# A change to a kernel

A Trainium2 kernel in raw Bass. Each change is traced through the code before it is run; then its result is given, and at the end why.

## The inputs

From the reference program:

~~~python
kernel_name = 'mk_adj_preln_d1_adj_r2_1b1718'
_drawn_inputs = setup_inputs
def setup_inputs(seed: int=0):
    np.random.seed(seed)
    _w = jnp.asarray
    def _rec_inputs():
        import jax
        import jax.numpy as jnp
        _gk = jax.random.key(seed)
        x = -0.0001538 + 1 * jax.random.normal(jax.random.fold_in(_gk, 1), (128, 128, 384), jnp.float32)
        _a = jax.random.bernoulli(jax.random.fold_in(_gk, 2), 0.125, (128, 128, 128))
        _a = jnp.logical_or(_a, jnp.swapaxes(_a, -1, -2))
        _a = jnp.logical_or(_a, jnp.eye(128, dtype=bool))
        adj = _a
        return (x, adj)
    x, adj = _rec_inputs()
    def _L0_gnn_setup():
        import jax, jax.numpy as jnp
        import numpy as np
        B, S, H = (4, 1024, 384)
        NUM_HEADS = 6
        HEAD_SIZE = H // NUM_HEADS
        NEG = -9000000000000000.0
        def _heads(x):
            b, s, _ = x.shape
            return x.reshape(b, s, NUM_HEADS, HEAD_SIZE).transpose(0, 2, 1, 3)
        key = jax.random.key(seed)
        ks = jax.random.split(key, 10)
        seq_inputs = jax.random.normal(ks[0], (B, S, H), dtype=jnp.float32)
        gm = jax.random.randint(ks[1], (B, S, S), 0, 2) > 0
        graph_mask = gm | jnp.eye(S, dtype=bool)[None]
        sc = 1.0 / np.sqrt(H)
        Wq = jax.random.normal(ks[2], (H, H), dtype=jnp.float32) * sc
        bq = jnp.zeros((H,), dtype=jnp.float32)
        Wk = jax.random.normal(ks[3], (H, H), dtype=jnp.float32) * sc
        bk = jnp.zeros((H,), dtype=jnp.float32)
        Wv = jax.random.normal(ks[4], (H, H), dtype=jnp.float32) * sc
        bv = jnp.zeros((H,), dtype=jnp.float32)
        Wf = jax.random.normal(ks[5], (H, H), dtype=jnp.float32) * sc
        bf = jnp.zeros((H,), dtype=jnp.float32)
        return {'seq_inputs': seq_inputs, 'Wq': Wq, 'bq': bq, 'Wk': Wk, 'bk': bk, 'Wv': Wv, 'bv': bv, 'Wf': Wf, 'bf': bf, 'graph_mask': graph_mask}
    _L0_gnn_all = _L0_gnn_setup()
    _L0_gnn_in = {k: v for k, v in _L0_gnn_all.items() if k in ('Wq', 'bq', 'Wk', 'bk', 'Wv', 'bv', 'Wf', 'bf')}
    del _L0_gnn_all
    return {'x': x, 'adj': adj, 'L0_gnn_Wq': _L0_gnn_in['Wq'], 'L0_gnn_bq': _L0_gnn_in['bq'], 'L0_gnn_Wk': _L0_gnn_in['Wk'], 'L0_gnn_bk': _L0_gnn_in['bk'], 'L0_gnn_Wv': _L0_gnn_in['Wv'], 'L0_gnn_bv': _L0_gnn_in['bv'], 'L0_gnn_Wf': _L0_gnn_in['Wf'], 'L0_gnn_bf': _L0_gnn_in['bf']}
def setup_inputs(seed=0):
    import zlib
    import numpy as np
    out = dict(_drawn_inputs(seed))
    spreads = {'L0_gnn_bq': (0.0, 0.8),
     'L0_gnn_bk': (0.0, 0.8),
     'L0_gnn_bv': (0.0, 0.1),
     'L0_gnn_bf': (0.0, 0.1)}
    factors = {}
    for name, (base, spread) in spreads.items():
        noise = np.random.default_rng([zlib.crc32(name.encode()), seed]).standard_normal(out[name].shape)
        drawn = base * np.exp(spread * noise) if base else spread * noise
        out[name] = jnp.asarray(drawn.astype(out[name].dtype))
    for name, factor in factors.items():
        out[name] = (out[name] * factor).astype(out[name].dtype)
    return out
~~~

## The kernel

This version passes the check below. Parts that the changes do not touch are left out, as marked.

~~~python
from contextlib import ExitStack
import concourse.bass as bass
from concourse import mybir
F32 = mybir.dt.float32
F16 = mybir.dt.float16
I32 = mybir.dt.int32
U8 = mybir.dt.uint8
ALU = mybir.AluOpType
ACT = mybir.ActivationFunctionType
AX = mybir.AxisListType
GRAPHS, NODES, FEAT = 128, 128, 384
HEADS, HEAD = 6, 64
PAIRS = HEADS // 2
KT = FEAT // 128
GROUP = 4
COLS = GROUP * NODES
DUOS = GRAPHS // 2
RING = 4
NEG = -9000000000000000.0
EPS = 1e-5
SCALE = 1.0 / HEAD ** 0.5
LOAD, STATS, NORM, TURN, AHEAD, VALUES = 7, 6, 5, 4, 2, 1
CONTEXT, LATE = 2, 3
EXPONENT = 0x7F800000
TOP = 16.0
TINY = 2.0 ** -100
FIRST, LOOP_END = 4, 56
ENDING = DUOS - 2
def graph_attention(nc, x, adj, Wq, bq, Wk, bk, Wv, bv, Wf, bf, out):
    ctx = ExitStack()
    with ctx:
        def sb(name, shape, dt=F32):
            return ctx.enter_context(nc.sbuf_tensor(name, shape, dt))
        def ps(name, shape):
            return ctx.enter_context(nc.psum_tensor(name, shape, F32))
        def sem(name):
            return ctx.enter_context(nc.semaphore(name))
        w_raw = {n: sb(f"w_raw_{n}", [128, KT, FEAT]) for n in "qkvf"}
        w_hi = {n: sb(f"w_hi_{n}", [128, KT, FEAT], F16) for n in "qkvf"}
        w_lo = {n: sb(f"w_lo_{n}", [128, KT, FEAT], F16) for n in "qkvf"}
        qk_bias = sb("qk_bias", [128, 2, PAIRS])
        bv_col = sb("bv_col", [128, KT])
        bv_wide = sb("bv_wide", [128, KT, 128])
        bf_rows = sb("bf_rows", [128, FEAT])
        out_bias = sb("out_bias", [128, FEAT])
        largest = sb("largest", [128, 4])
        largest_bias = sb("largest_bias", [128, 2])
        overall = sb("overall", [4, 1])
        bounded = sb("bounded", [4, 1])
        power = sb("power", [4, 1])
        diagonal = sb("diagonal", [4, 4])
        inverse = sb("inverse", [128, 4])
        w_scale = sb("w_scale", [128, 4])
        step_of = sb("step_of", [128, 4])
        unscale = sb("unscale", [128, 2])
        ident = sb("ident", [128, 128])
        ones = sb("ones", [128, 128])
# ... lines 58 to 85 left out
        y = sb("y", [128, 2, FEAT])
        ps_s = ps("ps_s", [128, 2, 2, 512])
        ps_qk = [ps(f"ps_qk{i}", [128, COLS]) for i in range(2)]
        ps_m = ps("ps_m", [128, 2, 512])
        w_loaded = {n: sem(f"w_loaded_{n}") for n in "qkvf"}
        b_loaded = sem("b_loaded")
        bv_loaded = sem("bv_loaded")
        bf_loaded = sem("bf_loaded")
        w_hi_ready = sem("w_hi_ready")
        w_lo_ready = sem("w_lo_ready")
        scale_step = sem("scale_step")
        largest_ready = sem("largest_ready")
        largest_ps = sem("largest_ps")
        diagonal_ready = sem("diagonal_ready")
        power_ps = sem("power_ps")
        scale_ready = sem("scale_ready")
        unscale_ready = sem("unscale_ready")
        pool_const = sem("pool_const")
        bv_ready = sem("bv_ready")
        ob_ps = sem("ob_ps")
        ob_ready = sem("ob_ready")
        x_loaded = [sem(f"x_loaded{r}") for r in range(RING)]
        xr_loaded = [sem(f"xr_loaded{r}") for r in range(RING)]
        adj_loaded = [sem(f"adj_loaded{p}") for p in range(2)]
        bn_done = sem("bn_done")
# ... lines 111 to 120 left out
        v_ps = sem("v_ps")
        v_hi_ready = sem("v_hi_ready")
        v_ready = sem("v_ready")
# ... lines 124 to 140 left out
        def valid(u):
            return not isinstance(u, int) or 0 <= u < DUOS
        def wait(eng, semaphore, value):
            if not isinstance(value, int) or value > 0:
                eng.wait_ge(semaphore, value)
        def slots(eng, slot, weights=lambda t: None):
            for t in range(-LOAD, FIRST):
                weights(t)
# ... lines 149 to 154 left out
        TILE = [(0, 0), (1, 0), (1, 1), (0, 1), (1, 2), (0, 2)]
# ... lines 156 to 158 left out
        block = ctx.enter_context(nc.Block())
        @block.sync
        def _(sp):
            def load_weight(n, w):
                sp.dma_start(w_raw[n][:, :, :], w.rearrange("(k p) n -> p k n", p=128)).then_inc(w_loaded[n], 16)
            def weights(t):
                column = lambda b: b.rearrange("(k p) -> p k", p=128)
                if t == 1 - LOAD:
                    load_weight("q", Wq)
                    load_weight("k", Wk)
                if t == 2 - LOAD:
                    load_weight("v", Wv)
                    load_weight("f", Wf)
                    with nc.allow_non_contiguous_dma(reason="bias vectors, once"):
                        sp.dma_start(bv_col[:, :], column(bv)).then_inc(bv_loaded, 16)
                        for i, b in enumerate((bq, bk)):
                            sp.dma_start(qk_bias[:, i, :], column(b)).then_inc(b_loaded, 16)
                    sp.dma_start(bf_rows[:, :], bf.rearrange("(a n) -> a n", a=1).to_broadcast([128, FEAT])
                                 ).then_inc(bf_loaded, 16)
            def slot(t, k):
                static = isinstance(t, int)
                if valid(t + LOAD):
                    u, r = t + LOAD, (k + LOAD) % RING
                    if static and t < FIRST:
                        wait(sp, h_ready, u - RING + 1)
                    else:
                        wait(sp, h_lo_ready, t + TURN + 1)
                    sp.dma_start(x_in[:, r, :, :], x_rows[:, bass.ds(2 * u, 2), :]).then_inc(x_loaded[r], 16)
                def store_first():
                    if valid(t - LATE):
                        wait(sp, y_ready, 2 * (t - LATE) + 1)
                        sp.dma_start(out_rows[:, bass.ds(2 * (t - LATE), 1), :].rearrange("n g f -> n (g f)"),
                                     x_res[:, (k - LATE) % RING, 0, :] if static and t - LATE >= ENDING else y[:, 0, :]
                                     ).then_inc(stored[0], 16)
                def turn_h():
                    if valid(t + TURN):
                        u, b = t + TURN, (k + TURN) % 2
                        if static:
                            wait(sp, h_lo_ready, u + 1)
                            wait(sp, v_ps, 2 * t + 2)
                            wait(sp, qk_ps, 3 * t + 6 if t >= 0 else 0)
                        sp.dma_start_transpose(ht[:, ((k + TURN) % RING) // 2, (k + TURN) % 2, :, :].rearrange("p a (g n) -> p (a g) n", g=2),
                                               h_parts[:, b, :, :].rearrange("p a n -> p (a n)")).then_inc(h_turned[b], 16)
                def load_residual():
                    if valid(t):
                        if not static or t >= FIRST:
                            wait(sp, parts_lo, 2 * t - 1)
                        sp.dma_start(x_res[:, k, :, :], x_rows[:, bass.ds(2 * t, 2), :]).then_inc(xr_loaded[k], 16)
                def turn_first():
                    if valid(t - 1):
                        if static:
                            wait(sp, parts_lo, 2 * t - 1)
                        sp.dma_start_transpose(pt[:, (k - 1) % 2, 0, :, :], parts[:, (k - 1) % 2, 0, :, :].rearrange("p a n -> p (a n)")
                                               ).then_inc(turned[(k - 1) % 2][0], 16)
                def store_second():
                    if valid(t - LATE):
                        wait(sp, y_ready, 2 * (t - LATE) + 2)
                        sp.dma_start(out_rows[:, bass.ds(2 * (t - LATE) + 1, 1), :].rearrange("n g f -> n (g f)"),
                                     x_res[:, (k - LATE) % RING, 1, :] if static and t - LATE >= ENDING else y[:, 1, :]
                                     ).then_inc(stored[1], 16)
                def turn_second():
                    if valid(t - 1):
                        if static:
                            wait(sp, parts_lo, 2 * t)
                        sp.dma_start_transpose(pt[:, (k - 1) % 2, 1, :, :], parts[:, (k - 1) % 2, 1, :, :].rearrange("p a n -> p (a n)")
                                               ).then_inc(turned[(k - 1) % 2][1], 16)
# ... lines 225 to 231 left out
                    store_first()
                    turn_h()
                    load_residual()
                    turn_first()
                    store_second()
                    turn_second()
                if k % 2 == 0 and valid(t + 2) and (not static or t >= -2):
                    at = 1 - k // 2
                    wait(sp, mask_ready, t)
                    sp.dma_start(adj_in[:, at, :, :], adj_rows[:, bass.ds(2 * t + GROUP, GROUP), :]
                                 ).then_inc(adj_loaded[at], 16)
            slots(sp, slot, weights)
            for i in range(2):
                sp.wait_ge(stored[i], 16 * DUOS)
        @block.tensor
        def _(pe):
            mm = nc.tensor.matmul
            def split_product(psum, parts_a, parts_b, inc):
                todo = [(a, b, i) for i in range(KT) for a, b in ((0, 0), (0, 1), (1, 0))]
                for n, (a, b, i) in enumerate(todo):
                    last = mm(psum, parts_a[a](i), parts_b[b](i), start=n == 0, stop=n == len(todo) - 1)
                last.then_inc(*inc)
            def output_bias():
                pe.wait_ge(bv_ready, 1)
                pe.wait_ge(w_loaded["f"], 16)
                for i in range(KT):
                    last = mm(ps_s[:, 0, 0, 0:FEAT], bv_wide[:, i, :], w_raw["f"][:, i, :], start=i == 0, stop=i == KT - 1)
                last.then_inc(ob_ps, 1)
            def weights(t):
                if t == -4:
                    pe.wait_ge(largest_ready, 1)
                    nc.tensor.transpose(ps_s[0:4, 0, 1, 0:128], largest[:, :], ident[:, :]).then_inc(largest_ps, 1)
                if t == -3:
                    pe.wait_ge(diagonal_ready, 1)
                    mm(ps_s[:, 0, 1, 128:132], ones[0:4, :], diagonal[:, :], start=True, stop=True).then_inc(power_ps, 1)
                    output_bias()
            pe.wait_ge(pool_const, 6)
            def slot(t, k):
                static = isinstance(t, int)
                def qk_tile(i):
                    if not valid(t + AHEAD):
                        return
                    tile = 3 * (k % 2) + i
                    wn, pair = "qk"[TILE[tile][0]], TILE[tile][1]
                    group, at = 1 - k // 2, slice(pair * 128, (pair + 1) * 128)
                    if k % 2 == 0 and i == 0:
                        for b in range(2):
                            wait(pe, h_turned[b], 8 * (t + AHEAD) + 16)
                    if static and t == -AHEAD and i < 2:
                        wait(pe, w_lo_ready, 1 + i)
                    wait(pe, qk_out, 3 * (t + AHEAD) + i - 1)
                    split_product(ps_qk[(k + i) % 2].rearrange("p (d n) -> p d n", d=2),
                                  [lambda i: w_hi[wn][:, i, at], lambda i: w_lo[wn][:, i, at]],
                                  [lambda i: ht[:, group, :, i, :], lambda i: ht[:, group, :, KT + i, :]], (qk_ps, 1))
                def values(i):
                    u = t + VALUES
                    if not valid(u):
                        return
                    ku = (k + VALUES) % RING
                    if i == 0:
                        wait(pe, ct_lo_ready, t - 2)
                        if static and u == 0:
                            wait(pe, w_lo_ready, 3)
                    else:
                        wait(pe, y_ready, 2 * (t - LATE) + 1)
                    at = slice(i * NODES, (i + 1) * NODES)
                    split_product(ps_m[:, i, 0:FEAT],
                                  [lambda n: ht[:, ku // 2, ku % 2, n, at], lambda n: ht[:, ku // 2, ku % 2, KT + n, at]],
                                  [lambda n: w_hi["v"][:, n, :], lambda n: w_lo["v"][:, n, :]], (v_ps, 1))
                def projection(i):
                    u = t - LATE
                    if not valid(u):
                        return
                    to, b = ps_m[:, 1 - i, 0:FEAT], (k - LATE) % 2
                    if static and u >= ENDING:
                        to = ps_s[:, i, 0, 0:FEAT] if u == ENDING else ps_qk[i][:, 0:FEAT]
                        wait(pe, ct_lo_ready, 2 * u - ENDING + 1 + i)
                    elif i == 0:
                        wait(pe, ct_lo_ready, u + 1)
                        if static and u == 0:
                            wait(pe, w_lo_ready, 4)
                    elif valid(t + VALUES):
                        wait(pe, v_ready, 2 * (t + VALUES) + 1)
                    split_product(to, [lambda n: ct_hi[:, b, i, n, :], lambda n: ct_lo[:, b, i, n, :]],
                                  [lambda n: w_hi["f"][:, n, :], lambda n: w_lo["f"][:, n, :]], (proj_ps, 1))
# ... lines 317 to 371 left out
                if static and t > DUOS:
                    context(0, t - 2, (k - 2) % RING)
                    projection(0)
                    context(1, t - 2, (k - 2) % RING)
                    projection(1)
                    return
                qk_tile(0)
                qk_tile(1)
                projection(0)
                values(0)
                qk_tile(2)
                values(1)
                projection(1)
# ... lines 385 to 387 left out
                context(1, t - CONTEXT, (k - CONTEXT) % RING)
                context(0, t - CONTEXT, (k - CONTEXT) % RING)
            slots(pe, slot, weights)
        @block.scalar
        def _(act):
            activation = nc.scalar.activation
            def upper_weights():
                act.wait_ge(scale_ready, 1)
                for n in "qkvf":
                    i = "qkvf".index(n)
                    activation(w_hi[n][:, :, :], w_raw[n][:, :, :], ACT.Copy, scale=w_scale[:, i:i + 1]
                               ).then_inc(w_hi_ready, 1)
            def weights(t):
                if t == -3:
                    upper_weights()
            def slot(t, k):
                static = isinstance(t, int)
                def qk_upper(i):
                    if not valid(t + AHEAD):
                        return
                    which, pair = TILE[3 * (k % 2) + i]
                    wait(act, qk_ps, 3 * (t + AHEAD) + i + 1)
                    if k % 2 == 0 and i == 0:
                        wait(act, scores_ps, 2 * t)
                    if static and t == -AHEAD and i == 0:
                        wait(act, unscale_ready, 3)
                    activation((q_hi, k_hi)[which][:, 1 - k // 2, pair, :], ps_qk[(k + i) % 2][:, :], ACT.Identity,
                               bias=qk_bias[:, which, pair:pair + 1]).then_inc(qk_hi_ready, 1)
                def v_upper(i):
                    u = t + VALUES
                    if not valid(u):
                        return
                    wait(act, v_ps, 2 * u + 1 + i)
                    wait(act, ct_ps, u - RING + 1)
                    activation(v_hi[:, (k + VALUES) % RING, i, :], ps_m[:, i, 0:FEAT], ACT.Copy).then_inc(v_hi_ready, 1)
                def exponentials(i, odd, u=t - 1, b=(k - 1) % 2):
                    if not valid(u):
                        return
                    if odd == 0:
                        wait(act, max_ready, 2 * u + 1 + i)
                    for hd in range(odd * PAIRS, (odd + 1) * PAIRS):
                        last = activation(s[:, b, i, hd, :], s[:, b, i, hd, :], ACT.Exp,
                                          bias=neg_max[:, b, i, hd:hd + 1], accum_out=sums[:, b, i, hd:hd + 1])
                    if odd == 1:
                        last.then_inc(exp_done, 1)
# ... lines 433 to 449 left out
                def upper_probs(i):
                    u = t - 1
                    if not valid(u):
                        return
                    wait(act, probs_ready, 2 * u + 1 + i)
                    b = (k - 1) % 2
                    wait(act, turned[b][i], 8 * (u - b))
                    activation(parts[:, (k - 1) % 2, i, 0, :], s[:, (k - 1) % 2, i, :, :].rearrange("p h n -> p (h n)"),
                               ACT.Copy).then_inc(parts_hi, 1)
                def norm(i):
                    u, r, b = t + NORM, (k + NORM) % RING, (k + NORM) % 2
                    if not valid(u):
                        return
                    if i == 0:
                        wait(act, norm_ready, u + 1)
                        wait(act, h_lo_ready, u - 1)
                    last = activation(h[:, b, :, i, :], x_in[:, r, i, :].rearrange("p (a n) -> p a n", a=KT), ACT.Relu,
                                      bias=shift[:, b, i, 1:2], scale=rstd[:, b, i, 1:2])
                    if i == 1:
                        last.then_inc(h_ready, 1)
                def upper_h():
                    u, b = t + NORM, (k + NORM) % 2
                    if not valid(u):
                        return
                    wait(act, h_ready, u + 1)
                    wait(act, h_turned[b], 8 * (u - b))
                    activation(h_parts[:, b, 0, :], h[:, b, :, :, :].rearrange("p a g n -> p (a g n)"), ACT.Copy
                               ).then_inc(h_hi_ready, 1)
# ... lines 478 to 487 left out
                    v_upper(0)
                    exponentials(0, 0, t, k % 2)
                    exponentials(0, 1, t, k % 2)
                    v_upper(1)
                    upper_probs(1)
                    return
                upper_context()
                exponentials(0, 0)
                qk_upper(0)
                exponentials(0, 1)
                exponentials(1, 0)
                qk_upper(1)
                exponentials(1, 1)
# ... lines 501 to 510 left out
        def _(dve):
            tt = nc.vector.tensor_tensor
            scalar = nc.vector.tensor_scalar
            def low_weights(names):
                for n in names:
                    i = "qkvf".index(n)
                    dve.wait_ge(w_hi_ready, i + 1)
                    nc.vector.scalar_tensor_tensor(out=w_lo[n][:, :, :], in0=w_raw[n][:, :, :],
                                                   scalar=w_scale[:, i:i + 1], in1=w_hi[n][:, :, :],
                                                   op0=ALU.mult, op1=ALU.subtract).then_inc(w_lo_ready, 1)
            def largest_of(n):
                i = "qkvf".index(n)
                dve.wait_ge(w_loaded[n], 16)
                nc.vector.tensor_reduce(largest[:, "qkvf".index(n):"qkvf".index(n) + 1], w_raw[n][:, :, :], AX.XY, ALU.max,
                                        apply_absolute_value=True).then_inc(scale_step, 1)
            def largest_of_bias():
                dve.wait_ge(b_loaded, 32)
                nc.vector.tensor_reduce(largest_bias[:, :], qk_bias[:, :, :], AX.X, ALU.max,
                                        apply_absolute_value=True).then_inc(scale_step, 1)
                dve.wait_ge(scale_step, 5)
                tt(largest[:, 0:2], largest[:, 0:2], largest_bias[:, :], ALU.max).then_inc(largest_ready, 1)
            def common_power():
                dve.wait_ge(largest_ps, 1)
                nc.vector.tensor_reduce(overall[:, :], ps_s[0:4, 0, 1, 0:128], AX.X, ALU.max).then_inc(scale_step, 1)
                dve.wait_ge(scale_step, 6)
                scalar(bounded[:, :], overall[:, :], TINY, None, ALU.max).then_inc(scale_step, 1)
                dve.wait_ge(scale_step, 7)
                scalar(power[:, :].bitcast(I32), bounded[:, :].bitcast(I32), EXPONENT, None, ALU.bitwise_and
                       ).then_inc(scale_step, 1)
                dve.wait_ge(scale_step, 8)
                tt(diagonal[:, :], ident[0:4, 0:4], power[:, :].to_broadcast([4, 4]), ALU.mult
                   ).then_inc(diagonal_ready, 1)
            def scales():
                dve.wait_ge(power_ps, 1)
                nc.vector.reciprocal(inverse[:, :], ps_s[:, 0, 1, 128:132]).then_inc(scale_step, 1)
                dve.wait_ge(scale_step, 9)
                scalar(w_scale[:, :], inverse[:, :], TOP, None, ALU.mult).then_inc(scale_ready, 1)
                scalar(step_of[:, :], ps_s[:, 0, 1, 128:132], 1.0 / TOP, None, ALU.mult).then_inc(scale_step, 1)
                dve.wait_ge(scale_ready, 1)
                tt(qk_bias[:, :, :], qk_bias[:, :, :], w_scale[:, 0:2].unsqueeze(2).to_broadcast([128, 2, PAIRS]),
                   ALU.mult).then_inc(unscale_ready, 1)
                dve.wait_ge(scale_step, 10)
                scalar(unscale[:, 0:1], step_of[:, 0:1], step_of[:, 1:2], SCALE, ALU.mult, ALU.mult
                       ).then_inc(unscale_ready, 1)
                tt(unscale[:, 1:2], step_of[:, 2:3], step_of[:, 3:4], ALU.mult).then_inc(unscale_ready, 1)
            def output_bias():
                dve.wait_ge(ob_ps, 1)
                dve.wait_ge(bf_loaded, 16)
                tt(out_bias[:, :], ps_s[:, 0, 0, 0:FEAT], bf_rows[:, :], ALU.add).then_inc(ob_ready, 1)
            def weights(t):
                if t == -5:
                    largest_of("q")
                    largest_of("k")
                if t == -4:
                    largest_of("v")
                    largest_of("f")
                    largest_of_bias()
                    common_power()
                    scales()
                if t == -3:
                    low_weights("qk")
                    output_bias()
                if t == -1:
                    low_weights("vf")
            def slot(t, k):
                static = isinstance(t, int)
                def residual(i, u=t - LATE):
                    if not valid(u):
                        return
                    wait(dve, proj_ps, 2 * u + 1 + i)
                    if i == 0:
                        wait(dve, xb_ready, u + 1)
                    if static and u >= ENDING:
                        to = x_res[:, u % RING, i, :]
                        nc.vector.scalar_tensor_tensor(out=to, in0=ps_s[:, i, 0, 0:FEAT] if u == ENDING else ps_qk[i][:, 0:FEAT],
                                                       scalar=unscale[:, 1:2], in1=to, op0=ALU.mult, op1=ALU.add
                                                       ).then_inc(y_ready, 1)
                        return
                    wait(dve, stored[i], 16 * u)
                    ku = u % RING if static else (k - LATE) % RING
                    nc.vector.scalar_tensor_tensor(out=y[:, i, :], in0=ps_m[:, 1 - i, 0:FEAT], scalar=unscale[:, 1:2],
                                                   in1=x_res[:, ku, i, :], op0=ALU.mult, op1=ALU.add
                                                   ).then_inc(y_ready, 1)
                def qk_lower(i):
                    if not valid(t + AHEAD):
                        return
                    which, pair = TILE[3 * (k % 2) + i]
                    wait(dve, qk_hi_ready, 3 * (t + AHEAD) + i + 1)
                    upper = (q_hi, k_hi)[which][:, 1 - k // 2, pair, :]
                    lower = (q_lo, k_lo)[which][:, 1 - k // 2, pair, :]
                    nc.vector.scalar_tensor_tensor(out=lower, in0=ps_qk[(k + i) % 2][:, :],
                                                   scalar=qk_bias[:, which, pair:pair + 1], in1=upper,
                                                   op0=ALU.add, op1=ALU.subtract).then_inc(qk_out, 1)
                def reciprocals(i, u=t - 1, b=(k - 1) % 2):
                    if not valid(u):
                        return
                    wait(dve, exp_done, 2 * u + 1 + i)
                    nc.vector.reciprocal(inv_sums[:, b, i, :], sums[:, b, i, :]).then_inc(inv_ready, 1)
                def masked_scores(i, u, b):
                    if not valid(u):
                        return
                    wait(dve, scores_ps, 2 * u + 1 + i)
                    wait(dve, mask_ready, u + 1)
                    wait(dve, parts_lo, 2 * u - 3 + i)
                    nc.vector.scalar_tensor_tensor(
                        out=s[:, b, i, :, :], in0=ps_s[:, i, :, 0:PAIRS * NODES], scalar=unscale[:, 0:1],
                        in1=mask[:, i:i + 1, :].to_broadcast([128, HEADS, NODES]),
                        op0=ALU.mult, op1=ALU.add).then_inc(masked, 1)
# ... lines 619 to 624 left out
                def spread():
                    u = t + STATS
                    if not valid(u):
                        return
                    r = (k + STATS) % RING
                    wait(dve, x_loaded[r], 4 * (u - r) + 16)
                    wait(dve, norm_ready, u - 1)
                    for i in range(2):
                        nc.vector.bn_stats(stats[:, r % 2, i, :], x_in[:, r, i, :]).then_inc(bn_done, 1)
                def spread_done():
                    if valid(t + STATS):
                        wait(dve, bn_done, 2 * (t + STATS) + 2)
                def mean_and_variance():
                    if not valid(t + STATS):
                        return
                    b = (k + STATS) % 2
                    for i in range(2):
                        nc.vector.bn_aggr(moments[:, b, i, :], stats[:, b, i, :]).then_inc(moments_ready, 1)
# ... lines 643 to 648 left out
                def lower_context():
                    u = t - LATE
                    if not valid(u):
                        return
                    b = (k - LATE) % 2
                    wait(dve, ct_hi_ready, u + 1)
                    tt(ct_lo[:, b, :, :, :].rearrange("p g a n -> p g (a n)"), ps_m[:, :, 0:FEAT],
                       ct_hi[:, b, :, :, :].rearrange("p g a n -> p g (a n)"), ALU.subtract).then_inc(ct_lo_ready, 1)
                def lower_probs(i):
                    u = t - 1
                    if not valid(u):
                        return
                    wait(dve, parts_hi, 2 * u + 1 + i)
                    tt(parts[:, (k - 1) % 2, i, 1, :], s[:, (k - 1) % 2, i, :, :].rearrange("p h n -> p (h n)"),
                       parts[:, (k - 1) % 2, i, 0, :],
                       ALU.subtract).then_inc(parts_lo, 1)
                def lower_v(i):
                    u = t + VALUES
                    if not valid(u):
                        return
                    wait(dve, v_hi_ready, 2 * u + 1 + i)
                    tt(v_lo[:, (k + VALUES) % RING, i, :], ps_m[:, i, 0:FEAT], v_hi[:, (k + VALUES) % RING, i, :],
                       ALU.subtract).then_inc(v_ready, 1)
# ... lines 672 to 715 left out
                    maxima(1, t, now)
                    reciprocals(0, t, now)
                    residual(0)
                    lower_probs(1)
                    residual(1)
                    return
                masked_scores(1, t - 1, last)
                lower_context()
                maxima(1, t - 1, last)
                qk_lower(0)
                reciprocals(0)
                spread()
                spread_done()
# ... lines 729 to 742 left out
        def _(pool):
            nc.gpsimd.memset(ident[:, :], 0.0).then_inc(pool_const, 1)
            nc.gpsimd.memset(ones[:, :], 1.0).then_inc(pool_const, 1)
            nc.gpsimd.memset(minus_half[:, :], -0.5).then_inc(pool_const, 1)
            nc.gpsimd.memset(minus_one[:, :], -1.0).then_inc(pool_const, 1)
            nc.gpsimd.memset(eps[:, :], EPS).then_inc(pool_const, 1)
            pool.wait_ge(pool_const, 5)
            nc.gpsimd.affine_select(out=ident[:, :], in_=ident[:, :], compare_op=ALU.not_equal, fill=1.0, base=0,
                                    pattern=[[-1, 128]], channel_multiplier=1).then_inc(pool_const, 1)
            pool.wait_ge(pool_const, 6)
            def weights(t):
                if t == -4:
                    pool.wait_ge(bv_loaded, 16)
                    nc.gpsimd.tensor_copy(bv_wide[:, :, :], bv_col[:, :].unsqueeze(2).to_broadcast([128, KT, 128])
                                          ).then_inc(bv_ready, 1)
            def slot(t, k):
                static = isinstance(t, int)
                def factors():
                    u, b = t + STATS, (k + STATS) % 2
                    if not valid(u):
                        return
                    wait(pool, h_ready, u - 1)
                    wait(pool, moments_ready, 2 * u + 2)
                    nc.gpsimd.tensor_tensor(rstd[:, b, :, 0:1], moments[:, b, :, 1:2],
                                            eps[:, :].unsqueeze(1).to_broadcast([128, 2, 1]), ALU.add
                                            ).then_inc(rstd_step, 1)
                    nc.gpsimd.tensor_tensor(shift[:, b, :, 0:1], moments[:, b, :, 0:1],
                                            minus_one[:, :].unsqueeze(1).to_broadcast([128, 2, 1]), ALU.mult
                                            ).then_inc(rstd_step, 1)
                    wait(pool, rstd_step, 3 * u + 2)
                    nc.gpsimd.tensor_tensor(rstd[:, b, :, 1:2], rstd[:, b, :, 0:1],
                                            minus_half[:, :].unsqueeze(1).to_broadcast([128, 2, 1]), ALU.pow
                                            ).then_inc(rstd_step, 1)
                    wait(pool, rstd_step, 3 * u + 3)
                    nc.gpsimd.tensor_tensor(shift[:, b, :, 1:2], shift[:, b, :, 0:1], rstd[:, b, :, 1:2], ALU.mult
                                            ).then_inc(norm_ready, 1)
# ... lines 779 to 788 left out
                def lower_h(u, b):
                    if not valid(u):
                        return
                    wait(pool, h_hi_ready, u + 1)
                    nc.gpsimd.tensor_tensor(h_parts[:, b, 1, :], h[:, b, :, :, :].rearrange("p a g n -> p (a g n)"),
                                            h_parts[:, b, 0, :], ALU.subtract).then_inc(h_lo_ready, 1)
                def biased_x():
# ... lines 796 to 798 left out
                    if static and u == 0:
                        pool.wait_ge(ob_ready, 1)
                    wait(pool, xr_loaded[r], 4 * (u - r) + 16)
                    nc.gpsimd.tensor_tensor(x_res[:, r, :, :], x_res[:, r, :, :],
                                            out_bias[:, :].unsqueeze(1).to_broadcast([128, 2, FEAT]), ALU.add
                                            ).then_inc(xb_ready, 1)
                def normalised(i):
                    u, b = t - 1, (k - 1) % 2
                    if not valid(u):
                        return
                    wait(pool, inv_ready, 2 * u + 1 + i)
                    nc.gpsimd.tensor_tensor(s[:, b, i, :, :], s[:, b, i, :, :],
                                            inv_sums[:, b, i, :].unsqueeze(2).to_broadcast([128, HEADS, NODES]),
                                            ALU.mult).then_inc(probs_ready, 1)
                if static and t < -1:
                    lower_h(t + TURN + 1, (k + TURN + 1) % 2)
                if static and t >= ENDING:
                    wait_for_mask()
                    mask_of()
                    normalised(0)
                    normalised(1)
# ... lines 820 to 830 left out
_INS = ["x", "adj"] + [f"L0_gnn_{n}" for n in ("Wq", "bq", "Wk", "bk", "Wv", "bv", "Wf", "bf")]
def kernel(**inputs):
# ... lines 833 to 838 left out
    for name in _INS:
        a = _np.ascontiguousarray(inputs[name])
        arrays[f"in_{name}"] = a
        args.append(nc.dram_tensor(f"in_{name}", a.shape, _mybir.dt.from_np(a.dtype), kind="ExternalInput").ap())
    shape = inputs["x"].shape
    args.append(nc.dram_tensor("out_0", shape, _mybir.dt.float32, kind="ExternalOutput").ap())
# ... lines 845 to 848 left out
~~~

## The check

Each version is built for the chip and then run in the instruction-level simulator with its race detector on. The run must end, and the outputs must be finite and agree with the reference within bounds. A version can fail by a data race, a semaphore race, a deadlock, NaN or inf, wrong values, a read of memory that it has not written, or a refusal by the build. The simulator fills memory that was never written with NaN and refuses most reads of bytes that still belong to an earlier tile.

## Change 1, to the kernel above

~~~diff
--- before.py
+++ after.py
@@ -39,16 +39,17 @@
         w_hi = {n: sb(f"w_hi_{n}", [128, KT, FEAT], F16) for n in "qkvf"}
         w_lo = {n: sb(f"w_lo_{n}", [128, KT, FEAT], F16) for n in "qkvf"}
         qk_bias = sb("qk_bias", [128, 2, PAIRS])
+        bias_rows = sb("bias_rows", [3 * KT, 128])
         bv_col = sb("bv_col", [128, KT])
         bv_wide = sb("bv_wide", [128, KT, 128])
         bf_rows = sb("bf_rows", [128, FEAT])
         out_bias = sb("out_bias", [128, FEAT])
         largest = sb("largest", [128, 4])
         largest_bias = sb("largest_bias", [128, 2])
-        overall = sb("overall", [4, 1])
-        bounded = sb("bounded", [4, 1])
-        power = sb("power", [4, 1])
-        diagonal = sb("diagonal", [4, 4])
+        overall = sb("overall", [2, 2])
+        bounded = sb("bounded", [2, 2])
+        power = sb("power", [2, 2])
+        diagonal = sb("diagonal", [2, 2, 2])
         inverse = sb("inverse", [128, 4])
         w_scale = sb("w_scale", [128, 4])
         step_of = sb("step_of", [128, 4])
@@ -89,7 +90,6 @@
         ps_m = ps("ps_m", [128, 2, 512])
         w_loaded = {n: sem(f"w_loaded_{n}") for n in "qkvf"}
         b_loaded = sem("b_loaded")
-        bv_loaded = sem("bv_loaded")
         bf_loaded = sem("bf_loaded")
         w_hi_ready = sem("w_hi_ready")
         w_lo_ready = sem("w_lo_ready")
@@ -101,6 +101,8 @@
         scale_ready = sem("scale_ready")
         unscale_ready = sem("unscale_ready")
         pool_const = sem("pool_const")
+        bias_ps = sem("bias_ps")
+        bv_turned = sem("bv_turned")
         bv_ready = sem("bv_ready")
         ob_ps = sem("ob_ps")
         ob_ready = sem("ob_ready")
@@ -162,28 +164,22 @@
             def load_weight(n, w):
                 sp.dma_start(w_raw[n][:, :, :], w.rearrange("(k p) n -> p k n", p=128)).then_inc(w_loaded[n], 16)
             def weights(t):
-                column = lambda b: b.rearrange("(k p) -> p k", p=128)
-                if t == 1 - LOAD:
+                if t == 2 - LOAD:
                     load_weight("q", Wq)
                     load_weight("k", Wk)
-                if t == 2 - LOAD:
-                    load_weight("v", Wv)
-                    load_weight("f", Wf)
-                    with nc.allow_non_contiguous_dma(reason="bias vectors, once"):
-                        sp.dma_start(bv_col[:, :], column(bv)).then_inc(bv_loaded, 16)
-                        for i, b in enumerate((bq, bk)):
-                            sp.dma_start(qk_bias[:, i, :], column(b)).then_inc(b_loaded, 16)
-                    sp.dma_start(bf_rows[:, :], bf.rearrange("(a n) -> a n", a=1).to_broadcast([128, FEAT])
-                                 ).then_inc(bf_loaded, 16)
             def slot(t, k):
                 static = isinstance(t, int)
-                if valid(t + LOAD):
+                def load_x():
+                    if not valid(t + LOAD):
+                        return
                     u, r = t + LOAD, (k + LOAD) % RING
                     if static and t < FIRST:
                         wait(sp, h_ready, u - RING + 1)
                     else:
                         wait(sp, h_lo_ready, t + TURN + 1)
                     sp.dma_start(x_in[:, r, :, :], x_rows[:, bass.ds(2 * u, 2), :]).then_inc(x_loaded[r], 16)
+                if not static or t != 1 - TURN:
+                    load_x()
                 def store_first():
                     if valid(t - LATE):
                         wait(sp, y_ready, 2 * (t - LATE) + 1)
@@ -235,6 +231,12 @@
                     turn_first()
                     store_second()
                     turn_second()
+                if static and t == 1 - TURN:
+                    load_weight("v", Wv)
+                    load_weight("f", Wf)
+                    load_x()
+                    sp.dma_start(bf_rows[:, :], bf.rearrange("(a n) -> a n", a=1).to_broadcast([128, FEAT])
+                                 ).then_inc(bf_loaded, 16)
                 if k % 2 == 0 and valid(t + 2) and (not static or t >= -2):
                     at = 1 - k // 2
                     wait(sp, mask_ready, t)
@@ -257,14 +259,21 @@
                 for i in range(KT):
                     last = mm(ps_s[:, 0, 0, 0:FEAT], bv_wide[:, i, :], w_raw["f"][:, i, :], start=i == 0, stop=i == KT - 1)
                 last.then_inc(ob_ps, 1)
+            def turn_bias():
+                pe.wait_ge(b_loaded, 48)
+                nc.tensor.transpose(ps_s[:, 1, 0, 0:3 * KT], bias_rows[:, :], ident[0:3 * KT, 0:3 * KT]).then_inc(bias_ps, 1)
+            def turn_largest(c):
+                pe.wait_ge(largest_ready, 2 * c + 1)
+                nc.tensor.transpose(ps_s[0:2, c, 1, 0:128], largest[:, 2 * c:2 * c + 2], ident[:, :]).then_inc(largest_ps, 1)
+            def spread_power(c):
+                pe.wait_ge(diagonal_ready, c + 1)
+                mm(ps_s[:, c, 1, 128:130], ones[0:2, :], diagonal[:, c, :], start=True, stop=True).then_inc(power_ps, 1)
             def weights(t):
                 if t == -4:
-                    pe.wait_ge(largest_ready, 1)
-                    nc.tensor.transpose(ps_s[0:4, 0, 1, 0:128], largest[:, :], ident[:, :]).then_inc(largest_ps, 1)
+                    turn_bias()
+                    turn_largest(0)
                 if t == -3:
-                    pe.wait_ge(diagonal_ready, 1)
-                    mm(ps_s[:, 0, 1, 128:132], ones[0:4, :], diagonal[:, :], start=True, stop=True).then_inc(power_ps, 1)
-                    output_bias()
+                    spread_power(0)
             pe.wait_ge(pool_const, 6)
             def slot(t, k):
                 static = isinstance(t, int)
@@ -292,6 +301,8 @@
                         wait(pe, ct_lo_ready, t - 2)
                         if static and u == 0:
                             wait(pe, w_lo_ready, 3)
+                        if static and u == 1:
+                            wait(pe, v_ready, 2)
                     else:
                         wait(pe, y_ready, 2 * (t - LATE) + 1)
                     at = slice(i * NODES, (i + 1) * NODES)
@@ -375,6 +386,16 @@
                     context(1, t - 2, (k - 2) % RING)
                     projection(1)
                     return
+                if static and t == -1:
+                    qk_tile(0)
+                    turn_largest(1)
+                    qk_tile(1)
+                    spread_power(1)
+                    qk_tile(2)
+                    output_bias()
+                    values(0)
+                    values(1)
+                    return
                 qk_tile(0)
                 qk_tile(1)
                 projection(0)
@@ -391,15 +412,17 @@
         @block.scalar
         def _(act):
             activation = nc.scalar.activation
-            def upper_weights():
-                act.wait_ge(scale_ready, 1)
-                for n in "qkvf":
-                    i = "qkvf".index(n)
-                    activation(w_hi[n][:, :, :], w_raw[n][:, :, :], ACT.Copy, scale=w_scale[:, i:i + 1]
-                               ).then_inc(w_hi_ready, 1)
+            for i, b in enumerate((bq, bk, bv)):
+                act.dma_start(bias_rows[i * KT:(i + 1) * KT, :], b.rearrange("(k p) -> k p", p=128)).then_inc(b_loaded, 16)
+            def upper_weight(n):
+                i = "qkvf".index(n)
+                act.wait_ge(scale_ready, i // 2 + 1)
+                activation(w_hi[n][:, :, :], w_raw[n][:, :, :], ACT.Copy, scale=w_scale[:, i:i + 1]
+                           ).then_inc(w_hi_ready, 1)
             def weights(t):
                 if t == -3:
-                    upper_weights()
+                    upper_weight("q")
+                    upper_weight("k")
             def slot(t, k):
                 static = isinstance(t, int)
                 def qk_upper(i):
@@ -410,7 +433,7 @@
                     if k % 2 == 0 and i == 0:
                         wait(act, scores_ps, 2 * t)
                     if static and t == -AHEAD and i == 0:
-                        wait(act, unscale_ready, 3)
+                        wait(act, unscale_ready, 2)
                     activation((q_hi, k_hi)[which][:, 1 - k // 2, pair, :], ps_qk[(k + i) % 2][:, :], ACT.Identity,
                                bias=qk_bias[:, which, pair:pair + 1]).then_inc(qk_hi_ready, 1)
                 def v_upper(i):
@@ -490,6 +513,18 @@
                     exponentials(0, 1, t, k % 2)
                     v_upper(1)
                     upper_probs(1)
+                    return
+                if static and t == -1:
+                    qk_upper(0)
+                    qk_upper(1)
+                    upper_weight("v")
+                    qk_upper(2)
+                    norm(0)
+                    v_upper(0)
+                    norm(1)
+                    v_upper(1)
+                    upper_h()
+                    upper_weight("f")
                     return
                 upper_context()
                 exponentials(0, 0)
@@ -521,57 +556,60 @@
             def largest_of(n):
                 i = "qkvf".index(n)
                 dve.wait_ge(w_loaded[n], 16)
-                nc.vector.tensor_reduce(largest[:, "qkvf".index(n):"qkvf".index(n) + 1], w_raw[n][:, :, :], AX.XY, ALU.max,
-                                        apply_absolute_value=True).then_inc(scale_step, 1)
+                nc.vector.tensor_reduce(largest[:, i:i + 1], w_raw[n][:, :, :], AX.XY, ALU.max,
+                                        apply_absolute_value=True).then_inc(largest_ready if n in "vf" else scale_step, 1)
             def largest_of_bias():
-                dve.wait_ge(b_loaded, 32)
-                nc.vector.tensor_reduce(largest_bias[:, :], qk_bias[:, :, :], AX.X, ALU.max,
-                                        apply_absolute_value=True).then_inc(scale_step, 1)
-                dve.wait_ge(scale_step, 5)
+                dve.wait_ge(bias_ps, 1)
+                nc.vector.tensor_copy(bv_col[:, :], ps_s[:, 1, 0, 2 * KT:3 * KT]).then_inc(bv_turned, 1)
+                nc.vector.tensor_reduce(largest_bias[:, :], ps_s[:, 1, 0, 0:2 * KT].rearrange("p (a k) -> p a k", a=2), AX.X,
+                                        ALU.max, apply_absolute_value=True).then_inc(scale_step, 1)
+                dve.wait_ge(scale_step, 3)
                 tt(largest[:, 0:2], largest[:, 0:2], largest_bias[:, :], ALU.max).then_inc(largest_ready, 1)
-            def common_power():
-                dve.wait_ge(largest_ps, 1)
-                nc.vector.tensor_reduce(overall[:, :], ps_s[0:4, 0, 1, 0:128], AX.X, ALU.max).then_inc(scale_step, 1)
-                dve.wait_ge(scale_step, 6)
-                scalar(bounded[:, :], overall[:, :], TINY, None, ALU.max).then_inc(scale_step, 1)
-                dve.wait_ge(scale_step, 7)
-                scalar(power[:, :].bitcast(I32), bounded[:, :].bitcast(I32), EXPONENT, None, ALU.bitwise_and
+            def common_power(c, steps):
+                dve.wait_ge(largest_ps, c + 1)
+                nc.vector.tensor_reduce(overall[:, c:c + 1], ps_s[0:2, c, 1, 0:128], AX.X, ALU.max).then_inc(scale_step, 1)
+                dve.wait_ge(scale_step, steps + 1)
+                scalar(bounded[:, c:c + 1], overall[:, c:c + 1], TINY, None, ALU.max).then_inc(scale_step, 1)
+                dve.wait_ge(scale_step, steps + 2)
+                scalar(power[:, c:c + 1].bitcast(I32), bounded[:, c:c + 1].bitcast(I32), EXPONENT, None, ALU.bitwise_and
                        ).then_inc(scale_step, 1)
+                dve.wait_ge(scale_step, steps + 3)
+                tt(diagonal[:, c, :], ident[0:2, 0:2], power[:, c:c + 1].to_broadcast([2, 2]), ALU.mult
+                   ).then_inc(diagonal_ready, 1)
+            def scales(c, steps):
+                at = slice(2 * c, 2 * c + 2)
+                dve.wait_ge(power_ps, c + 1)
+                nc.vector.reciprocal(inverse[:, at], ps_s[:, c, 1, 128:130]).then_inc(scale_step, 1)
+                dve.wait_ge(scale_step, steps + 4)
+                scalar(w_scale[:, at], inverse[:, at], TOP, None, ALU.mult).then_inc(scale_ready, 1)
+                scalar(step_of[:, at], ps_s[:, c, 1, 128:130], 1.0 / TOP, None, ALU.mult).then_inc(scale_step, 1)
+            def scales_qk():
+                scales(0, 3)
+                dve.wait_ge(scale_ready, 1)
+                tt(qk_bias[:, :, :], ps_s[:, 1, 0, 0:2 * KT].rearrange("p (a k) -> p a k", a=2),
+                   w_scale[:, 0:2].unsqueeze(2).to_broadcast([128, 2, PAIRS]), ALU.mult).then_inc(unscale_ready, 1)
                 dve.wait_ge(scale_step, 8)
-                tt(diagonal[:, :], ident[0:4, 0:4], power[:, :].to_broadcast([4, 4]), ALU.mult
-                   ).then_inc(diagonal_ready, 1)
-            def scales():
-                dve.wait_ge(power_ps, 1)
-                nc.vector.reciprocal(inverse[:, :], ps_s[:, 0, 1, 128:132]).then_inc(scale_step, 1)
-                dve.wait_ge(scale_step, 9)
-                scalar(w_scale[:, :], inverse[:, :], TOP, None, ALU.mult).then_inc(scale_ready, 1)
-                scalar(step_of[:, :], ps_s[:, 0, 1, 128:132], 1.0 / TOP, None, ALU.mult).then_inc(scale_step, 1)
-                dve.wait_ge(scale_ready, 1)
-                tt(qk_bias[:, :, :], qk_bias[:, :, :], w_scale[:, 0:2].unsqueeze(2).to_broadcast([128, 2, PAIRS]),
-                   ALU.mult).then_inc(unscale_ready, 1)
-                dve.wait_ge(scale_step, 10)
                 scalar(unscale[:, 0:1], step_of[:, 0:1], step_of[:, 1:2], SCALE, ALU.mult, ALU.mult
                        ).then_inc(unscale_ready, 1)
+            def scales_vf():
+                scales(1, 8)
+                dve.wait_ge(scale_step, 13)
                 tt(unscale[:, 1:2], step_of[:, 2:3], step_of[:, 3:4], ALU.mult).then_inc(unscale_ready, 1)
             def output_bias():
                 dve.wait_ge(ob_ps, 1)
                 dve.wait_ge(bf_loaded, 16)
                 tt(out_bias[:, :], ps_s[:, 0, 0, 0:FEAT], bf_rows[:, :], ALU.add).then_inc(ob_ready, 1)
             def weights(t):
-                if t == -5:
+                if t == -4:
                     largest_of("q")
                     largest_of("k")
-                if t == -4:
-                    largest_of("v")
-                    largest_of("f")
                     largest_of_bias()
-                    common_power()
-                    scales()
+                    common_power(0, 3)
+                    scales_qk()
                 if t == -3:
                     low_weights("qk")
-                    output_bias()
-                if t == -1:
-                    low_weights("vf")
+                if t == 0:
+                    low_weights("f")
             def slot(t, k):
                 static = isinstance(t, int)
                 def residual(i, u=t - LATE):
@@ -718,6 +756,30 @@
                     residual(0)
                     lower_probs(1)
                     residual(1)
+                    return
+                if static and t == -2:
+                    qk_lower(0)
+                    largest_of("v")
+                    qk_lower(1)
+                    largest_of("f")
+                    qk_lower(2)
+                    spread()
+                    spread_done()
+                    mean_and_variance()
+                    return
+                if static and t == -1:
+                    common_power(1, 8)
+                    qk_lower(0)
+                    scales_vf()
+                    spread()
+                    spread_done()
+                    mean_and_variance()
+                    qk_lower(1)
+                    low_weights("v")
+                    qk_lower(2)
+                    output_bias()
+                    lower_v(0)
+                    lower_v(1)
                     return
                 masked_scores(1, t - 1, last)
                 lower_context()
@@ -751,8 +813,8 @@
                                     pattern=[[-1, 128]], channel_multiplier=1).then_inc(pool_const, 1)
             pool.wait_ge(pool_const, 6)
             def weights(t):
-                if t == -4:
-                    pool.wait_ge(bv_loaded, 16)
+                if t == -2:
+                    pool.wait_ge(bv_turned, 1)
                     nc.gpsimd.tensor_copy(bv_wide[:, :, :], bv_col[:, :].unsqueeze(2).to_broadcast([128, KT, 128])
                                           ).then_inc(bv_ready, 1)
             def slot(t, k):
@@ -810,6 +872,10 @@
                     nc.gpsimd.tensor_tensor(s[:, b, i, :, :], s[:, b, i, :, :],
                                             inv_sums[:, b, i, :].unsqueeze(2).to_broadcast([128, HEADS, NODES]),
                                             ALU.mult).then_inc(probs_ready, 1)
+                if static and t == -1 - TURN:
+                    factors()
+                    lower_h(0, 0)
+                    return
                 if static and t < -1:
                     lower_h(t + TURN + 1, (k + TURN + 1) % 2)
                 if static and t >= ENDING:
~~~

### Trace

1. Hunks in order.
- Buffers: `bias_rows` [9,128] is new; `overall`, `bounded`, `power` become [2,2] and `diagonal` [2,2,2].
- Semaphores: `bv_loaded` goes; `bias_ps` and `bv_turned` come.
- SP: q,k load at t=-5. v,f load at t=-3, followed by the x load for u=4 and `bf_rows`.
- PE: adds `turn_bias` (bank ps_s(1,0)), `turn_largest(c)` and `spread_power(c)` (bank ps_s(c,1)), a `v_ready` wait at u=1, and its own t=-1 order with `output_bias` in ps_s(0,0).
- ACT: three bias DMAs, weights in two halves, its own t=-1 order.
- DVE: scale steps split by c, special slots at t=-2 and t=-1, low f at t=0.
- Pool: `bv_wide` at t=-2, swapped order at t=-5.

2. Operand legality.
- `transpose(ps_s[:, 1, 0, 0:3 * KT], bias_rows[:, :], ident[0:9, 0:9])` has K=9 and output [128,9] in fp32.
- `turn_largest` takes [128,2] to [2,128].
- `spread_power` multiplies ones[0:2,:] by diagonal[:,c,:], [2,2], into [128,2].
- Bias DMAs write partitions 0-2, 3-5 and 6-8, in contiguous 512-byte rows, from the ACT queue.
- `tt(qk_bias, ps_s[...], w_scale...)` has a single PSUM input.
- The transposed columns are bq 0-2, bk 3-5 and bv 6-8. The reads 0:6 and 6:9 match, and the old (k p) to p,k layout is kept. All nine rows are written before the read, because `b_loaded` 48 is the sum of all three DMAs.

3. `scale_step` by hand.
- At t=-4: q,k give 2, bias gives 3 (waits 3).
- `common_power(0, 3)`: 4, 5, 6, with waits 4, 5, 6.
- `scales(0, 3)`: reciprocal 7 (waits 7), step_of 8 (waits 8).
- At t=-1, `common_power(1, 8)`: 9, 10, 11 with equal waits. `scales(1, 8)`: 12 (waits 12), then 13 (waits 13).
- All increments are on DVE and every count agrees.

4. Other counters.
- `largest_ready` is 1 after bias and 3 after v,f; `2 * c + 1` gives 1 and 3.
- `scale_ready` is 1 then 2; `i // 2 + 1` gives 1,1,2,2.
- `unscale_ready` reaches 2 at t=-4, which is what ACT waits for. The third increment covers column 1. Its first reader is `residual` at t=3, whose `proj_ps` wait follows PE's wait for `w_lo_ready` 4, and DVE raises that count only after writing the column.
- `w_lo_ready` runs q=1, k=2, v=3, f=4, and the consumers wait for 1, 2, 3 and 4.

5. Does t=-4 to t=-3 lock? DVE waits for `bias_ps`, which PE gives after the ACT DMAs queued first. DVE then gives `largest_ready` 1, PE `largest_ps` 1, DVE `diagonal_ready` 1, and PE moves to t=-3 (no tile is valid at -4) and gives `power_ps` 1. No step needs a later DVE slot.

6. SP at t=-3. `turn_h` for u=1 waits `h_lo_ready` 2, which Pool produces at t=-4 from ACT's u=1. The deferred x load has u=4, slot 0, and waits `h_ready` 1. DVE needs that x at t=-2. Before it, DVE waits for w_loaded v and f, issued just earlier on SP. Nothing SP awaits depends on these. In the looped slots `not static` keeps `load_x` first.

7. Pool at t=-5. `factors()` has u=1 and waits `moments_ready` 4 from DVE at t=-5; `lower_h(0, 0)` waits `h_hi_ready` 1 from ACT at t=-5, which needs `norm_ready` 1 from t=-6. The old call had (k+5)%2 = 0 with k=3, so the indices agree. The early return skips hidden mask code, but the printed adjacency loads start at t=-2, and residual loads at 0.

8. DVE, PE and ACT at t=-1 (k=3).
- PE: qk_tile(0) waits `qk_out` 2; turn_largest(1) waits 3 from DVE t=-2; qk_tile(1) waits `qk_out` 3; spread_power(1) waits `diagonal_ready` 2.
- DVE: `common_power(1, 8)` needs only `largest_ps` 2; qk_lower(0) needs ACT's first tile; scales_vf needs `power_ps` 2.
- ACT: qk_upper(0) and (1), then v, needing `scale_ready` 2.
- DVE then does spread (u=5, `norm_ready` 4), qk_lower(1) and low v (`w_hi_ready` 3). PE's qk_tile(2) waits `qk_out` 4, given by qk_lower(0), which read the same ps_qk[1]. qk_lower(2) follows.
- PE output_bias waits `bv_ready`, from Pool t=-2 after `bv_turned`. DVE's output_bias waits `ob_ps` and `bf_loaded`.
- ACT norm(0), u=4, waits `norm_ready` 5 (Pool t=-2) and `h_lo_ready` 3. upper_h waits `h_turned[0]` 32, after u=0 and u=2 were turned by t=-2. w_hi f follows.
No cycle.

9. Is work dropped by the three special slots? At t=-2 the valid printed parts are the three qk tiles and the statistics for u=4; both appear on DVE. At t=-1, values for u=0 and lower_v are also present, and ACT keeps norm and upper_h. Scores are partly unseen. `masked_scores(1, t - 1)` and the `scores_ps` wait of `2 * t` fit scores beginning at u=0 in slot 0.

10. Can scores at t=0 overwrite ps_s(0,0) before DVE's output_bias reads it? DVE's `qk_lower(2)` now comes before `output_bias()`, so `qk_out` 6 does not cover that read. PE at t=0 runs qk_tile(0), qk_tile(1), then values(0) with u=1, which now has `wait(pe, v_ready, 2)`. The second `v_ready` increment is lower_v(1), issued behind output_bias on DVE, whose queue the Trainium skill describes as strict FIFO. Output_bias does not share lower_v's bank, so this order rests on in-order DVE execution. The printed slot has no score call before values(0); the likely place is the omitted lines after projection(1).

11. The same wait protects ps_m. values(0) and values(1) for u=1 overwrite both halves, which ACT and DVE read for u=0. lower_v(1) comes after both v_upper reads through `v_hi_ready` and after lower_v(0). Reuse is ordered for both halves.

12. Other PSUM reads. Bank (1,0) is last read by the qk_bias product, before any qk_lower. Bank (1,1) is last read by step_of in scales_vf, before qk_lower(1). Bank (0,1) is read at t=-4. PE writes to (1,1) are separated by `diagonal_ready` 2. No two engines share a bank there without a semaphore between them.

13. Low f at DVE t=0 waits `w_hi_ready` 4 from the end of ACT t=-1, which does not depend on DVE t=0. Pool's `ob_ready` wait for u=0 cannot stop DVE t=-1: that slot needs Pool only up to t=-2. SBUF grows by about half a KiB; the total cannot be formed from the printed lines.

14. Weighing. Counts, operands and the startup chain all close. The riskiest access is DVE's late read of ps_s(0,0) against the first scores; `wait(pe, v_ready, 2)` closes it, given the likely place of the omitted score calls. The forecast is a pass.

Verdict before the run: it passes the check (chance of passing: 85 in 100).

### Result

The version passed the check. It also gave the right result on a Trainium2 chip.

## Why change 1 passed

A near version failed with a data race:

~~~text
PsumBankConflict: PSUM bank conflict (core 0): PE WRITE(ps_m) and the earlier Activation READ(ps_m) both use PSUM bank 6, partitions 0-31, and nothing orders them: the earlier instruction is Activation instruction #26 and engine PE is only synchronized with Activation instructions through #24.
Prior Instruction I-3009 : ACT Activation wait:S[v_ps]>=1 out=[dt.float16@v_hi_set:[[3072, 128], [1, 384]]] in=[dt.float32@ps_m_set:[[1024, 128], [1, 384]], 0, 1, 0] func=ActivationFunctionType.Copy  update:S[v_hi_ready]++1
[cut]
~~~

From that version to this one:

~~~diff
--- before.py
+++ after.py
@@ -302,4 +302,6 @@
                         if static and u == 0:
                             wait(pe, w_lo_ready, 3)
+                        if static and u == 1:
+                            wait(pe, v_ready, 2)
                     else:
                         wait(pe, y_ready, 2 * (t - LATE) + 1)
~~~

The weakest place is PE's reuse of `ps_m` at t=0. `values(0)` for u=1 starts a new product in `ps_m[:, 0, ...]`, where ACT's `v_upper(0)` reads u=0. Its other wait, `wait(pe, ct_lo_ready, t - 2)`, is not emitted at a negative value. `qk_tile(1)` at t=0 waits `qk_out` 6, but that only reaches back to ACT's `qk_upper(2)`. The new ACT branch puts `qk_upper(2)`, `norm(0)`, `v_upper(0)` in that order.

The near version lacks `wait(pe, v_ready, 2)`, and its message fits this count: PE is synchronized through Activation #24, while the unordered read is #26, waiting `S[v_ps]>=1`, in bank 6. Only `v_upper(0)` for u=0 waits `v_ps` 1, and `qk_upper(2)` stands two instructions before it, which fits #26 and #24. The part of the message shown gives PE's write only as `PE WRITE(ps_m)`; the one added wait stands in `values(0)` for u=1, and with it the race is gone.

With the wait, PE needs both `lower_v` results. `lower_v(1)` follows `lower_v(0)` on DVE and waits `v_hi_ready` 2, so both ACT and both DVE reads of u=0 are covered. The deciding rule is the message's: accesses by two engines to one bank and quadrant need an order. The PSUM skill page says the same for the chip. What ordered this in the earlier kernel lies in left-out slot order.

The trace in hindsight. The forecast was right. Step 11 decided it: the `v_ready` wait orders the reuse of both halves of `ps_m`, and the near version's bank 6 message confirms the need. Step 10 met the same wait first, but for the `ps_s` read in `output_bias`; where the first score calls stand rests on left-out lines, so that part was a guess, and the pass settles it only in the simulator and the one chip run. Step 14 ranks that access riskiest, though the failure shown without the wait is on `ps_m`. Step 9 also leaned on unseen score code.

To carry over. When a startup slot gets its own instruction order, check each PSUM bank reused in the next slot: an old wait on another counter may have covered the last read only because of the old order.
